# A change to a kernel

A Trainium2 kernel in raw Bass for eight cores. Each change is traced through the code before it is run; then its result is given, and at the end why.

## The inputs

From the reference program:

~~~python
kernel_name = 'mk_cond_resid_d1_seqx_r4_a0b8fd'
_drawn_inputs = setup_inputs
def setup_inputs(seed: int=0):
    np.random.seed(seed)
    _w = jnp.asarray
    def _rec_inputs():
        import jax
        import jax.numpy as jnp
        _rk = jax.random.key(seed)
        x = -0.000125 + 0.9999 * jax.random.normal(jax.random.fold_in(_rk, 1), (32, 256, 256), jnp.float32)
        _lenS = 256 - jax.random.randint(jax.random.fold_in(_rk, 7), (32,), 0, max(1, 256 // 4) + 1, jnp.int32)
        _lenS2 = 256 - jax.random.randint(jax.random.fold_in(_rk, 8), (32,), 0, max(1, 256 // 4) + 1, jnp.int32)
        cond_1024 = -0.00493535 + 1.00056 * jax.random.normal(jax.random.fold_in(_rk, 11), (32, 256), jnp.float32)
        return (x, cond_1024)
    x, cond_1024 = _rec_inputs()
    def _L0_cond_setup():
        import jax, jax.numpy as jnp
        import numpy as np
        import math
        N, T, D, H = (64, 128, 256, 256)
        key = jax.random.key(seed)
        k1, k2, k3, k4 = jax.random.split(key, 4)
        x = jax.random.normal(k1, (N, T, D), dtype=jnp.float32)
        h0 = jax.random.normal(k2, (N, H), dtype=jnp.float32)
        Wx = jax.random.normal(k3, (D, 4 * H), dtype=jnp.float32) / math.sqrt(D)
        Wh = jax.random.normal(k4, (H, 4 * H), dtype=jnp.float32) / math.sqrt(H)
        b = jnp.zeros((4 * H,), dtype=jnp.float32)
        return {'x': x, 'h0': h0, 'Wx': Wx, 'Wh': Wh, 'b': b}
    _L0_cond_all = _L0_cond_setup()
    _L0_cond_in = {k: v for k, v in _L0_cond_all.items() if k in ('Wx', 'Wh', 'b')}
    del _L0_cond_all
    return {'x': x, 'cond_1024': cond_1024, 'L0_cond_Wx': _L0_cond_in['Wx'], 'L0_cond_Wh': _L0_cond_in['Wh'], 'L0_cond_b': _L0_cond_in['b']}
def setup_inputs(seed=0):
    import zlib
    import numpy as np
    out = dict(_drawn_inputs(seed))
    spreads = {'L0_cond_b': (0.0, 0.1)}
    factors = {'cond_1024': 4.679}
    for name, (base, spread) in spreads.items():
        noise = np.random.default_rng([zlib.crc32(name.encode()), seed]).standard_normal(out[name].shape)
        drawn = base * np.exp(spread * noise) if base else spread * noise
        out[name] = jnp.asarray(drawn.astype(out[name].dtype))
    for name, factor in factors.items():
        out[name] = (out[name] * factor).astype(out[name].dtype)
    return out
~~~

## The kernel

This version passes the check below. Parts that the changes do not touch are left out, as marked.

~~~python
from contextlib import ExitStack, contextmanager
import concourse.bass as bass
from concourse import mybir
F32 = mybir.dt.float32
F16 = mybir.dt.float16
BF16 = mybir.dt.bfloat16
F32R = mybir.dt.float32r
I32 = mybir.dt.int32
ACT = mybir.ActivationFunctionType
ALU = mybir.AluOpType
AX_X = mybir.AxisListType.X
CORES = 8
P = 128
B, T, D, H = 32, 256, 256, 256
GATES = 4
ROWS = B // CORES
SEGMENTS = 16
SEG_LEN = T // SEGMENTS
COLS = SEGMENTS * ROWS
BLOCKS = H // P
REGIONS = GATES * BLOCKS
GATE_I, GATE_F, GATE_O, GATE_G = range(GATES)
ORDER = tuple((gate, m) for m in range(BLOCKS) for gate in (GATE_I, GATE_F, GATE_G)) + ((GATE_O, 0), (GATE_O, 1))
R_IFG = (range(0, 3), range(3, 6))
R_O = range(6, 8)
PARTS = 3
HALF = SEG_LEN // 2
BANKS = 8
GATE_BANKS = 3
TILE_BANKS = BANKS - GATE_BANKS
BANK = 512
WARM_ENTRY = 8
WARM_UP = 20
BRIDGE = (3, 8)
TOP_BANK = 1
H_SCALE = 2.0 ** 14
W_TOP = 2.0 ** 14
W_LEAST = 2.0 ** -20
EXPONENT = 0x7F800000
TOLERANCE = 2.0 ** -19
DELTA_LIMIT = 2.0 ** -10 * H_SCALE
DELTA_CHUNK = 4
DELTA_CHUNKS = SEG_LEN // DELTA_CHUNK
PLAN = [(HALF, SEG_LEN), (0, 3 * SEG_LEN // 4), (0, 0), (0, 0)]
GENERAL = [(0, 0)] * SEGMENTS
COARSE_STEP, DIRECT_STEP, DELTA_STEP, GENERAL_STEP = range(4)
# ... lines 47 to 49 left out
        self.kind = kind
# ... lines 51 to 61 left out
    for at, (n, place) in enumerate(flat):
        kind = GENERAL_STEP if general else COARSE_STEP if place < plan[n][1] else DELTA_STEP
# ... lines 64 to 66 left out
    for step, after in zip(steps, steps[1:]):
        step.fresh = after.kind in (COARSE_STEP, DIRECT_STEP)
    return steps
MAIN = steps_of(PLAN, 0, 0, False)
REST = steps_of(GENERAL, len(MAIN), len(PLAN), True)
ALL_FULL = next(s.t for s in MAIN if not s.coarse and s.place < HALF)
for s in MAIN[ALL_FULL:]:
    s.bank_set = (s.t - ALL_FULL) % 2
LAST_SWEEP = len(PLAN) - 1
EXACT = [s for s in MAIN + REST if not s.fresh]
for number, s in enumerate(EXACT):
    s.h_count = number + 1
HATS = [s for s in MAIN if not s.fresh and s.sweep < LAST_SWEEP]
# ... lines 80 to 82 left out
    s.hat_needed = max([u.hat_count for u in HATS if u.place == s.place and u.sweep < s.sweep], default=0)
FULL_FROM = {next(s.t for s in MAIN if not s.coarse): REGIONS,
             next(s.t for s in MAIN if not s.coarse and s.place < HALF): 2 * REGIONS}
WLO_PIECES = 8
WLO_AT = 4
W_PIECES = 2 * BLOCKS
CUT_BY_DVE = 2
COARSE, FULL = ([(half, r, full) for half in (1, 0) for r in range(REGIONS)] for full in (False, True))
TILES = COARSE + FULL
NUMBER = [(FULL if full else COARSE).index((half, r, full)) + 1 for half, r, full in TILES]
PRODUCTS = [(tile, kind, k) for tile in range(REGIONS, len(TILES)) for kind in (("hi", "lo", "cross") if TILES[tile][2] else ("hi",))
            for k in range(BLOCKS)]
STEP_PRODUCTS = [0,0]+[4]*4+[7]*9+[6]*5+[3]
assert sum(STEP_PRODUCTS) == len(PRODUCTS)
def products_of(t):
    before = sum(STEP_PRODUCTS[:t])
    return PRODUCTS[before:before + STEP_PRODUCTS[t]] if t < len(STEP_PRODUCTS) else []
def tiles_done(t, full):
    return [tile for tile, kind, k in (products_of(t - 1) if t > 0 else [])
            if TILES[tile][2] == full and k == BLOCKS - 1 and kind == ("cross" if full else "hi")]
WHOLE, FEW, REST_OF_HALF = slice(0, HALF), slice(0, HALF // 2), slice(HALF // 2, HALF)
COPIES = {"act": [(0, WHOLE), (1, WHOLE), (4, FEW), (2, WHOLE), (5, FEW), (7, FEW), (6, REST_OF_HALF), (5, REST_OF_HALF), (3, REST_OF_HALF)],
          "dve": [(3, FEW), (6, FEW), (7, REST_OF_HALF), (4, REST_OF_HALF)]}
FIRST_PRODUCTS = [(0, tile) for tile in range(5)] + [(1, 0), (1, 1), (1, 2), (0, 5), (1, 3), (0, 6), (1, 4), (0, 7), (1, 5), (1, 6), (1, 7)]
LATER_COARSE = [tile for tile in range(REGIONS, len(TILES)) if not TILES[tile][2]]
for tile in LATER_COARSE:
    COPIES["act" if NUMBER[tile] % 2 else "dve"].append((tile, WHOLE))
COARSE_FROM = {1: (range(REGIONS), FEW), HALF // 2: (range(REGIONS), REST_OF_HALF), HALF: (LATER_COARSE, WHOLE)}
STORE_ENDS = (4, 8, 12, 14, 15, 16)
def lstm_residual(nc, x, h0, Wx, Wh, bias, eye, out):
    ctx = ExitStack()
    with ctx:
        def sb(name, shape, dt=F32):
            return ctx.enter_context(nc.sbuf_tensor(name, shape, dt))
        def sem(name):
            return ctx.enter_context(nc.semaphore(name))
# ... lines 119 to 122 left out
        wh_hi = sb("wh_hi", [P, BLOCKS, REGIONS, P], F16)
        wh_lo = sb("wh_lo", [P, BLOCKS, REGIONS, P], F16)
        bias_sb = sb("bias_sb", [P, REGIONS])
# ... lines 126 to 142 left out
        x_sb = sb("x_sb", [P, SEG_LEN, BLOCKS, COLS])
        x_hi = sb("x_hi", [P, BLOCKS, SEG_LEN, COLS], F32R)
        x_lo = sb("x_lo", [P, BLOCKS, SEG_LEN, COLS], F32R)
# ... lines 146 to 149 left out
        h_hi = sb("h_hi", [P, BLOCKS, ROWS + COLS], F16)
        h_lo = sb("h_lo", [P, BLOCKS, ROWS + COLS], F16)
        h_hat = sb("h_hat", [P, SEG_LEN, BLOCKS, ROWS + COLS], F16)
        delta = sb("delta", [P, SEG_LEN, BLOCKS, ROWS + COLS], F16)
# ... lines 154 to 157 left out
        tanh_g = sb("tanh_g", [P, BLOCKS, COLS])
        sig_o = sb("sig_o", [P, BLOCKS, COLS])
# ... lines 160 to 167 left out
        table = sb("table", [1, 1])
        psum = ctx.enter_context(nc.psum_tensor("psum", [P, BANKS, BANK], F32))
# ... lines 170 to 172 left out
        s_bias = sem("bias_loaded")
# ... lines 174 to 176 left out
        s_zero = sem("states_zeroed")
# ... lines 178 to 189 left out
        s_xhi = [[sem(f"x_hi{half}{k}_ready") for k in range(BLOCKS)] for half in range(2)]
        s_xlo = [sem(f"x_lo{half}_ready") for half in range(2)]
        s_coarse_tile = sem("coarse_projection_in_psum")
# ... lines 193 to 198 left out
        s_tanh_g = [sem(f"tanh_g{m}_ready") for m in range(BLOCKS)]
        s_sig_if = [sem(f"sig_if{m}_ready") for m in range(BLOCKS)]
        s_sig_o = sem("sig_o_ready")
# ... lines 202 to 216 left out
        N_STORES = len(STORE_ENDS)
        def own(tile, m):
            return tile[:, m, ROWS:ROWS + COLS]
        def agrees_of(part):
            size = BLOCKS * (COLS - ROWS)
            return agrees[:, part * size:(part + 1) * size].rearrange("p (m c) -> p m c", m=BLOCKS)
        def gate_psum(s, bank):
            return psum[:, s.bank_set * GATE_BANKS + bank, 0:3 * COLS]
        def tile_psum(tile):
            bank = tile if tile < REGIONS else GATE_BANKS + tile % TILE_BANKS
            return psum[:, bank].rearrange("p (l c) -> p l c", c=COLS)
        def coarse_copied(engine, tiles, part):
            for by, copies in COPIES.items():
                counts = [n + 1 for n, (tile, piece) in enumerate(copies) if tile in tiles and piece.start < part.stop and part.start < piece.stop]
                if counts:
                    engine.wait_ge(s_coarse[by], counts[-1])
        def coarse_copy(tile, part):
            half, r, full = TILES[tile]
            return xw_coarse[:, places(half), r][:, part], tile_psum(tile)[:, part]
        def full_copied(engine, count):
            engine.wait_ge(s_xwlo, count)
        def places(half):
            return slice(half * HALF, (half + 1) * HALF)
        def gate_blocks(part):
            return slice(part * REGIONS // 2, (part + 1) * REGIONS // 2)
        opened = {}
        @contextmanager
        def general_path(engine, name):
            opened[name] = nc.cur_bb
            engine.br("main_" + name)
            with nc.body("general_" + name, valid_engines=[engine.engine]):
                yield
                engine.br("agreed_" + name)
            nc.switch_bb("main_" + name)
# ... lines 251 to 257 left out
        def _(sp):
            def store_all(y_before):
                start = 0
                for end in STORE_ENDS:
                    sp.wait_ge(s_y, y_before + end)
                    sp.dma_start(out[:, start:end], y_sb[:, start:end]).then_inc(s_stored, 16)
                    start = end
            with general_path(sp, "sp"):
                store_all(SEG_LEN)
                sp.wait_ge(s_stored, 16 * 2 * N_STORES)
            sp.dma_start(wx_raw[:, 0], Wx[:, 0]).then_inc(s_wx[0], 16)
            sp.dma_start(x_sb[:, places(1)], x[:, places(1)]).then_inc(s_x[1], 16)
            sp.dma_start(wx_raw[:, 1], Wx[:, 1]).then_inc(s_wx[1], 16)
            sp.dma_start(bias_sb[:, :], bias).then_inc(s_bias, 16)
            sp.dma_start(eye_sb[:, :], eye).then_inc(s_eye_in, 16)
            for k in range(BLOCKS):
                for part in range(2):
                    sp.dma_start(wh_raw[:, k, gate_blocks(part)], Wh[:, k, gate_blocks(part)]).then_inc(s_wh[k][part], 16)
            sp.dma_start(h0_sb[:, :], h0).then_inc(s_small, 16)
            sp.dma_start(x_sb[:, places(0)], x[:, places(0)]).then_inc(s_x[0], 16)
            store_all(0)
            leave_if_agreed(sp, "sp")
            sp.wait_ge(s_stored, 16 * N_STORES)
        @block.gpsimd
        def _(pool):
            def run(steps):
                for s in steps:
                    h_of = h_f32[s.sweep % 2][:, s.place]
                    if s.last:
                        pool.wait_ge(s_h[0], s.h_count)
                        pool.wait_ge(s_h[1], s.h_count)
                        nc.gpsimd.tensor_tensor(y_sb[:, s.place], h_of, x_sb[:, s.place], ALU.add).then_inc(s_y, 1)
            with general_path(pool, "pool"):
                pool.wait_ge(s_stored, 16 * N_STORES)
                run(REST)
            nc.gpsimd.memset(h_hi[:].bitcast(I32), 0).then_inc(s_zero, 1)
            nc.gpsimd.memset(h_lo[:].bitcast(I32), 0).then_inc(s_zero, 1)
            nc.gpsimd.memset(c[:], 0.0).then_inc(s_zero, 1)
            nc.gpsimd.memset(h_hat[:].bitcast(I32), 0).then_inc(s_zero, 1)
            nc.gpsimd.memset(delta[:].bitcast(I32), 0).then_inc(s_zero, 1)
            def rest_wx(k):
                pool.wait_ge(s_wxhi["dve"], k + 1)
                if k:
                    pool.wait_ge(s_wxhi["act"], 1)
                nc.gpsimd.tensor_tensor(wx_lo[:, k], wx_raw[:, k], wx_hi[:, k].bitcast(F32), ALU.subtract).then_inc(s_wxlo, 1)
            for k in range(BLOCKS):
                rest_wx(k)
            pool.wait_ge(s_x[0], 16)
            nc.gpsimd.tensor_copy(x_hi[:, 1, places(0)], x_sb[:, places(0), 1]).then_inc(s_xhi[0][1], 1)
            pool.wait_ge(s_small, 16)
            pool.wait_ge(s_scale, 5)
            nc.gpsimd.tensor_scalar(h0_scaled[:, :], h0_sb[:, :], w_unscale[:, 0:1], None, ALU.mult).then_inc(s_h0, 1)
            pool.wait_ge(s_h0, 1)
            nc.gpsimd.tensor_copy(h0_parts[:, 0], h0_scaled[:, :]).then_inc(s_h0, 1)
            pool.wait_ge(s_h0, 2)
            nc.gpsimd.tensor_tensor(h0_rest[:, :], h0_scaled[:, :], h0_parts[:, 0], ALU.subtract).then_inc(s_h0, 1)
            pool.wait_ge(s_h0, 3)
            nc.gpsimd.tensor_copy(h0_parts[:, 1], h0_rest[:, :]).then_inc(s_h0, 1)
            pool.wait_ge(s_h0, 4)
            nc.gpsimd.tensor_tensor(h0_parts[:, 2], h0_rest[:, :], h0_parts[:, 1], ALU.subtract).then_inc(s_h0, 1)
            last_opens = next(s.t for s in MAIN if s.sweep == LAST_SWEEP)
            run(MAIN[:last_opens])
            for m in range(BLOCKS):
                pool.wait_ge(s_c[m], last_opens)
                nc.gpsimd.tensor_copy(c_before[:, m], own(c, m)).then_inc(s_before, 1)
            run(MAIN[last_opens:])
            leave_if_agreed(pool, "pool")
            pool.nop()
        @block.scalar
        def _(act):
            act.wait_ge(s_ones, 1)
            nc.scalar.activation(table[:, :], ones[0:1, 0:1], ACT.Sigmoid)
            def cut_coarse(tile, part):
                r = TILES[tile][1]
                act.wait_ge(s_coarse_tile, NUMBER[tile])
                to, projection = coarse_copy(tile, part)
                nc.scalar.activation(to, projection, ACT.Identity, bias=bias_sb[:, r:r + 1]).then_inc(s_coarse["act"], 1)
            def first_gate(out, r, function):
                act.wait_ge(s_coarse_tile, r + 1)
                return nc.scalar.activation(out, tile_psum(r)[:, 0], function, bias=bias_sb[:, r:r + 1])
            def cut_tile(tile):
                half, r, full = TILES[tile]
                act.wait_ge(s_tile, NUMBER[tile])
                nc.scalar.activation(xw_hi[:, places(half), r], tile_psum(tile),
                                     ACT.Identity, bias=bias_sb[:, r:r + 1]).then_inc(s_xwhi, 1)
            unscale = act.alloc_register("unscale")
            def renew(s):
# ... lines 345 to 348 left out
            def run(steps):
                for s in steps:
                    t = s.t
                    for m in range(BLOCKS):
                        act.wait_ge(s_ifg[m], t)
                        nc.scalar.activation(sig_if[:, m].rearrange("p f c -> p (f c)"), gate_psum(s, m)[:, 0:2 * COLS],
                                             ACT.Sigmoid, scale=unscale).then_inc(s_sig_if[m], 1)
                        nc.scalar.activation(tanh_g[:, m], gate_psum(s, m)[:, 2 * COLS:3 * COLS], ACT.Tanh,
                                             scale=unscale).then_inc(s_tanh_g[m], 1)
                    act.wait_ge(s_o, t)
                    nc.scalar.activation(sig_o[:].rearrange("p m c -> p (m c)"), gate_psum(s, BLOCKS)[:, 0:2 * COLS],
                                         ACT.Sigmoid, scale=unscale).then_inc(s_sig_o, 1)
                    for m in range(BLOCKS):
                        act.wait_ge(s_c[m], t + 1)
                        nc.scalar.activation(tanh_c[:, m], own(c, m), ACT.Tanh).then_inc(s_tanh_c[m], 1)
                    if t > 1 and t <= len(MAIN) and MAIN[t - 1].hat_count:
                        renew(MAIN[t - 1])
                    if t == 1:
                        cut_coarse(6, REST_OF_HALF)
                        cut_coarse(5, REST_OF_HALF)
                    if t == 2:
                        cut_coarse(3, REST_OF_HALF)
                        nc.scalar.activation(eye_scaled[:, :], eye_sb[:, :], ACT.Copy, scale=full_scale[:, 0:1]).then_inc(s_eye, 1)
                    for tile in tiles_done(t, full=False):
                        if (tile, WHOLE) in COPIES["act"]:
                            cut_coarse(tile, WHOLE)
                    for tile in tiles_done(t, full=True):
                        cut_tile(tile)
            with general_path(act, "act"):
                run(REST)
            act.wait_ge(s_x[1], 16)
            nc.scalar.activation(x_hi[:, 1, places(1)], x_sb[:, places(1), 1], ACT.Copy).then_inc(s_xhi[1][1], 1)
            act.wait_ge(s_wx[1], 16)
            nc.scalar.activation(wx_hi[:, 1, gate_blocks(1)], wx_raw[:, 1, gate_blocks(1)], ACT.Copy).then_inc(s_wxhi["act"], 1)
            act.wait_ge(s_bias, 16)
            first_gate(sig_if[:, 0, 0], R_IFG[0][0], ACT.Sigmoid).then_inc(s_sig_if[0], 1)
            cut_coarse(0, WHOLE)
            first_gate(tanh_g[:, 0], R_IFG[0][2], ACT.Tanh).then_inc(s_tanh_g[0], 1)
            cut_coarse(1, WHOLE)
            first_gate(sig_if[:, 1, 0], R_IFG[1][0], ACT.Sigmoid).then_inc(s_sig_if[1], 1)
            first_gate(tanh_g[:, 1], R_IFG[1][2], ACT.Tanh).then_inc(s_tanh_g[1], 1)
            first_gate(sig_o[:, 0], R_O[0], ACT.Sigmoid)
            first_gate(sig_o[:, 1], R_O[1], ACT.Sigmoid).then_inc(s_sig_o, 1)
            cut_coarse(4, FEW)
            cut_coarse(2, WHOLE)
            for m in range(BLOCKS):
                act.wait_ge(s_c[m], 1)
                nc.scalar.activation(tanh_c[:, m], own(c, m), ACT.Tanh).then_inc(s_tanh_c[m], 1)
            cut_coarse(5, FEW)
            cut_coarse(7, FEW)
            act.wait_ge(s_scale, 3)
            nc.scalar.activation(wh_hi[:, 1, CUT_BY_DVE:], wh_raw[:, 1, CUT_BY_DVE:], ACT.Copy, scale=w_scale[:, 0:1]).then_inc(s_whi["act"], 1)
            act.wait_ge(s_scale, 6)
            act.reg_load(unscale, un_scale[0:1, 0:1].bitcast(I32))
# ... lines 403 to 406 left out
        def _(pe):
            def keep_warm(count):
                for _ in range(count):
                    nc.tensor.matmul(psum[:, 0], ones[:, 0:P], ones[:, :], start=True, stop=True, skip_group_check=True)
            def top_half(tile):
                return tile[:].bitcast(BF16).rearrange("p (n h) -> p h n", h=2)[:, 1]
            def product(to, weights, r, inputs, half, k, start=False):
                return nc.tensor.matmul(to, weights[:, k, r], inputs[:, k, places(half)], start=start, stop=False, skip_group_check=True)
            def take_bank(tile):
                before = tile - TILE_BANKS if tile >= REGIONS + TILE_BANKS else GATE_BANKS + tile % TILE_BANKS
                if TILES[before][2]:
                    full_copied(pe, NUMBER[before])
                else:
                    coarse_copied(pe, (before,), WHOLE)
            def high_product(tile, k):
                half, r, full = TILES[tile]
                pe.wait_ge(s_wxhi["dve"], k + 1)
                if k:
                    pe.wait_ge(s_wxhi["act"], 1)
                pe.wait_ge(s_xhi[half][k], 1)
                return product(tile_psum(tile), wx_hi, r, x_hi, half, k, start=(k == 0))
            def initial(tile, parts_and_weights):
                pe.wait_ge(s_h0, 2 + PARTS)
                for k in range(BLOCKS):
                    for parts, w in parts_and_weights:
                        for part in range(parts):
                            done = nc.tensor.matmul(tile_psum(tile)[:, 0, 0:ROWS], w[:, k, TILES[tile][1]],
                                                    h0_parts[:, part, k * ROWS:(k + 1) * ROWS], start=False, stop=False,
                                                    skip_group_check=True)
                return done
            def project(tile, kind, k):
                half, r, full = TILES[tile]
                if kind == "hi":
                    if k == 0:
                        take_bank(tile)
                    done = high_product(tile, k)
                elif kind == "lo":
                    pe.wait_ge(s_xlo[half], k + 1)
                    done = product(tile_psum(tile), wx_hi, r, x_lo, half, k)
                else:
                    pe.wait_ge(s_wxlo, k + 1)
                    done = product(tile_psum(tile), wx_lo, r, x_hi, half, k)
                if k == BLOCKS - 1 and kind == ("cross" if full else "hi"):
                    if half == 0 and not full:
                        done = initial(tile, ((1, wh_hi),))
                    elif half == 0:
                        pe.wait_ge(s_wlo, WLO_PIECES)
                        done = initial(tile, ((PARTS, wh_hi), (PARTS - 1, wh_lo)))
                    done.then_inc(s_tile if full else s_coarse_tile, 1)
            IFG0, IFG1, O = range(GATE_BANKS)
            def inject(s):
# ... lines 458 to 483 left out
            def recur(s, bank, k):
                if s.kind == DELTA_STEP:
                    return gates(s, bank, k, wh_hi, delta[:, (s.place - 1) % SEG_LEN])
                done = gates(s, bank, k, wh_hi, h_hat[:, (s.place - 1) % SEG_LEN])
                return done if s.coarse else gates(s, bank, k, wh_lo, h_hat[:, (s.place - 1) % SEG_LEN])
            def run(steps):
                for s in steps:
                    t = s.t
                    pe.wait_ge(s_hi[0], t)
                    recur(s, IFG0, 0)
                    pe.wait_ge(s_hi[1], t)
                    recur(s, IFG0, 1).then_inc(s_ifg[0], 1)
                    recur(s, IFG1, 0)
                    recur(s, IFG1, 1).then_inc(s_ifg[1], 1)
                    recur(s, O, 0)
                    recur(s, O, 1).then_inc(s_o, 1)
                    if t == 1:
                        pe.wait_ge(s_tanh_g[0], t + 1)
                        keep_warm(BRIDGE[0])
                    for tile, kind, k in products_of(t):
                        project(tile, kind, k)
                    if s is not MAIN[-1]:
                        inject(MAIN[t + 1])
# ... lines 507 to 509 left out
            def low(s, bank, k):
                return gates(s, bank, k, wh_hi, h_lo)
# ... lines 512 to 538 left out
            for k, tile in FIRST_PRODUCTS:
                done = high_product(tile, k)
                if k == BLOCKS - 1:
                    done.then_inc(s_coarse_tile, 1)
            coarse_copied(pe, (0, TOP_BANK), WHOLE)
            keep_warm(BRIDGE[0])
            pe.wait_ge(s_eye_in, 16)
            pe.wait_ge(s_wmax, W_PIECES + 3)
# ... lines 547 to 564 left out
        def _(dve):
            nc.vector.memset(ones[:, :], 1.0).then_inc(s_ones, 1)
            nc.vector.memset(w_max_of[:, W_PIECES:], W_LEAST).then_inc(s_wmax, 1)
            def copy_coarse(tile, part):
                r = TILES[tile][1]
                dve.wait_ge(s_coarse_tile, NUMBER[tile])
                to, projection = coarse_copy(tile, part)
                nc.vector.tensor_scalar(to, projection, bias_sb[:, r:r + 1], None, ALU.add).then_inc(s_coarse["dve"], 1)
            def rest_x(half, k):
                dve.wait_ge(s_xhi[half][k], 1)
                nc.vector.tensor_tensor(x_lo[:, k, places(half)], x_sb[:, places(half), k], x_hi[:, k, places(half)].bitcast(F32),
                                        ALU.subtract).then_inc(s_xlo[half], 1)
            def rest_wh(piece):
                k, part = divmod(piece, WLO_PIECES // BLOCKS)
                regions = slice(part * BLOCKS, (part + 1) * BLOCKS)
                dve.wait_ge(s_whi["dve"], BLOCKS)
                dve.wait_ge(s_whi["act"], 1)
                nc.vector.scalar_tensor_tensor(wh_lo[:, k, regions], wh_raw[:, k, regions], w_scale[:, 0:1], wh_hi[:, k, regions],
                                               ALU.mult, ALU.subtract).then_inc(s_wlo, 1)
            def rest_tile(tile):
                half, r, full = TILES[tile]
                dve.wait_ge(s_xwhi, NUMBER[tile])
                nc.vector.scalar_tensor_tensor(xw_lo[:, places(half), r], tile_psum(tile), bias_sb[:, r:r + 1],
                                               xw_hi[:, places(half), r].bitcast(F32), ALU.add, ALU.subtract).then_inc(s_xwlo, 1)
            def full_h(s, m):
                dve.wait_ge(s_tanh_c[m], s.t + 1)
# ... lines 591 to 593 left out
            def fresh_h(s, m):
                dve.wait_ge(s_tanh_c[m], s.t + 1)
                nc.vector.scalar_tensor_tensor(own(h_hat[:, s.place], m), sig_o[:, m], H_SCALE, tanh_c[:, m],
                                               ALU.mult, ALU.mult).then_inc(s_hi[m], 1)
# ... lines 598 to 616 left out
            def run(steps):
                for s in steps:
                    t = s.t
                    state = slice(0, COLS) if s.opens else slice(ROWS, ROWS + COLS)
                    I, F = range(2)
# ... lines 622 to 656 left out
                        delta_h(s, 1)
                    if s.last and (s.place % DELTA_CHUNK == DELTA_CHUNK - 1 or s.place == SEG_LEN - 2):
                        largest_delta(s)
                    if t == 1:
                        copy_coarse(7, REST_OF_HALF)
                        dve.wait_ge(s_x[0], 16)
                        nc.vector.tensor_copy(x_hi[:, 0, places(0)], x_sb[:, places(0), 0]).then_inc(s_xhi[0][0], 1)
                    if t == 2:
                        copy_coarse(4, REST_OF_HALF)
                        rest_x(0, 0)
                    if t == 3:
                        rest_x(0, 1)
                    if WLO_AT <= t < WLO_AT + WLO_PIECES:
                        rest_wh(t - WLO_AT)
                    for tile in tiles_done(t, full=False):
                        if (tile, WHOLE) in COPIES["dve"]:
                            copy_coarse(tile, WHOLE)
                    for tile in tiles_done(t - 1, full=True):
                        rest_tile(tile)
            end = MAIN[-1]
            with general_path(dve, "dve"):
# ... lines 678 to 688 left out
            def largest(k, part):
                dve.wait_ge(s_wh[k][part], 16)
                at = 2 * k + part
                nc.vector.tensor_reduce(w_max_of[:, at:at + 1], wh_raw[:, k, gate_blocks(part)].rearrange("p r n -> p (r n)"),
                                        AX_X, ALU.max, apply_absolute_value=True).then_inc(s_wmax, 1)
            def first_c(m):
                dve.wait_ge(s_sig_if[m], 1)
                dve.wait_ge(s_tanh_g[m], 1)
                nc.vector.tensor_tensor(own(c, m), sig_if[:, m, 0], tanh_g[:, m], ALU.mult).then_inc(s_c[m], 1)
            rest_x(1, 0)
            rest_x(1, 1)
            largest(0, 0)
            largest(0, 1)
            largest(1, 0)
            dve.wait_ge(s_zero, 5)
            first_c(0)
            largest(1, 1)
            dve.wait_ge(s_wmax, W_PIECES + 1)
            nc.vector.tensor_reduce(w_max[:, :], w_max_of[:, :], AX_X, ALU.max).then_inc(s_wmax, 1)
            dve.wait_ge(s_wmax, W_PIECES + 2)
            nc.vector.tensor_scalar(row_pow2[:, :].bitcast(I32), w_max[:, :].bitcast(I32), EXPONENT, None,
                                    ALU.bitwise_and).then_inc(s_wmax, 1)
            first_c(1)
            dve.wait_ge(s_row, 1)
            nc.vector.tensor_reduce(top_pow2[:, :], psum[0:1, TOP_BANK, 0:P], AX_X, ALU.max).then_inc(s_row_max, 1)
            dve.wait_ge(s_bias, 16)
            copy_coarse(3, FEW)
            dve.wait_ge(s_all_max, 1)
            nc.vector.tensor_copy(w_pow2[:, :], psum[:, TOP_BANK, P:P + 1]).then_inc(s_scale, 1)
            nc.vector.reciprocal(w_inv[:, :], psum[:, TOP_BANK, P:P + 1]).then_inc(s_scale, 1)
            dve.wait_ge(s_scale, 2)
            nc.vector.tensor_scalar(w_scale[:, :], w_inv[:, :], W_TOP, None, ALU.mult).then_inc(s_scale, 1)
# ... lines 721 to 725 left out
            nc.vector.tensor_scalar(eye_coarse[:, :], eye_sb[:, :], full_scale[:, 0:1], None, ALU.mult).then_inc(s_eye_coarse, 1)
            nc.vector.tensor_scalar(wh_hi[:, 0], wh_raw[:, 0], w_scale[:, 0:1], None, ALU.mult).then_inc(s_whi["dve"], 1)
            nc.vector.tensor_scalar(wh_hi[:, 1, :CUT_BY_DVE], wh_raw[:, 1, :CUT_BY_DVE], w_scale[:, 0:1], None,
                                    ALU.mult).then_inc(s_whi["dve"], 1)
            dve.wait_ge(s_sig_o, 1)
            copy_coarse(6, FEW)
            fresh_h(MAIN[0], 0)
            fresh_h(MAIN[0], 1)
            run(MAIN[1:])
# ... lines 735 to 758 left out
def core_program(nc, shapes):
    names = {n: nc.dram_tensor(n, shape, F32, kind="ExternalInput").ap() for n, shape in shapes.items()}
    y = nc.dram_tensor("y", [P, SEG_LEN, BLOCKS, COLS], F32, kind="ExternalOutput").ap()
# ... lines 762 to 773 left out
    bias = np.ascontiguousarray(np.asarray(L0_cond_b).reshape(GATES, BLOCKS, P)[g, m].T)
    eye = np.eye(P, dtype=np.float32)
    in_maps = []
    for core in range(CORES):
# ... lines 778 to 786 left out
    for core in range(CORES):
# ... lines 788 to 791 left out
~~~

## The check

Each version is built for the chip and then run in the instruction-level simulator with its race detector on. The run must end, and the outputs must be finite and agree with the reference within bounds. A version can fail by a data race, a semaphore race, a deadlock, NaN or inf, wrong values, a read of memory that it has not written, or a refusal by the build. The simulator fills memory that was never written with NaN and refuses most reads of bytes that still belong to an earlier tile.

## Change 1, to the kernel above

~~~diff
--- before.py
+++ after.py
@@ -27,11 +27,10 @@
 HALF = SEG_LEN // 2
 BANKS = 8
 GATE_BANKS = 3
-TILE_BANKS = BANKS - GATE_BANKS
 BANK = 512
 WARM_ENTRY = 8
-WARM_UP = 20
-BRIDGE = (3, 8)
+WARM_UP = 6
+BRIDGE = (3, 4)
 TOP_BANK = 1
 H_SCALE = 2.0 ** 14
 W_TOP = 2.0 ** 14
@@ -83,31 +82,63 @@
     s.hat_needed = max([u.hat_count for u in HATS if u.place == s.place and u.sweep < s.sweep], default=0)
 FULL_FROM = {next(s.t for s in MAIN if not s.coarse): REGIONS,
              next(s.t for s in MAIN if not s.coarse and s.place < HALF): 2 * REGIONS}
-WLO_PIECES = 8
-WLO_AT = 4
+WLO_PIECES = 4
 W_PIECES = 2 * BLOCKS
 CUT_BY_DVE = 2
-COARSE, FULL = ([(half, r, full) for half in (1, 0) for r in range(REGIONS)] for full in (False, True))
-TILES = COARSE + FULL
-NUMBER = [(FULL if full else COARSE).index((half, r, full)) + 1 for half, r, full in TILES]
-PRODUCTS = [(tile, kind, k) for tile in range(REGIONS, len(TILES)) for kind in (("hi", "lo", "cross") if TILES[tile][2] else ("hi",))
-            for k in range(BLOCKS)]
-STEP_PRODUCTS = [0,0]+[4]*4+[7]*9+[6]*5+[3]
-assert sum(STEP_PRODUCTS) == len(PRODUCTS)
+FIRST_ORDER = (1, 0, 5, 6, 7, 2, 3, 4)
+COARSE = [(1, r, False) for r in FIRST_ORDER] + [(0, r, False) for r in range(REGIONS)]
+FULL = [(1, r, True) for r in (5, 7, 0, 1, 2, 3, 4, 6)] + [(0, r, True) for r in (5, 6, 0, 1, 2, 3, 4, 7)]
+NUMBER = {tile: n + 1 for kind in (COARSE, FULL) for n, tile in enumerate(kind)}
+BANK_USERS = {
+    3: [(1, 3, False), (0, 1, False), (0, 4, False), (1, 0, True), (1, 3, True), (0, 0, True), (0, 7, True)],
+    4: [(1, 4, False), (0, 2, False), (0, 5, False), (0, 5, True), (0, 3, True)],
+    5: [(1, 5, False), (1, 5, True), (0, 6, False), (0, 6, True), (0, 4, True)],
+    6: [(1, 6, False), (0, 0, False), (0, 3, False), (0, 7, False), (1, 1, True), (1, 4, True), (0, 1, True)],
+    7: [(1, 7, False), (1, 7, True), (1, 2, True), (1, 6, True), (0, 2, True)],
+}
+BANK_OF = {tile: bank for bank, tiles in BANK_USERS.items() for tile in tiles}
+BANK_OF.update({(1, r, False): r for r in range(GATE_BANKS)})
+TILE_BEFORE = {after: tile for tiles in BANK_USERS.values() for tile, after in zip(tiles, tiles[1:])}
+KEPT = {after for after, tile in TILE_BEFORE.items() if after[2] and tile == (after[0], after[1], False)}
+def kinds_of(tile):
+    return ("lo", "cross") if tile in KEPT else ("hi", "lo", "cross") if tile[2] else ("hi",)
+def products(tile, *kinds):
+    return [(tile, kind, k) for kind in kinds or kinds_of(tile) for k in range(BLOCKS)]
+AHEAD = products((1, 5, True), "lo") + products((1, 7, True), "lo")
+PRODUCTS = products((1, 5, True), "cross")
+for r in range(3):
+    PRODUCTS += products((0, r, False))
+PRODUCTS += products((1, 7, True), "cross")
+for r in range(3, REGIONS):
+    PRODUCTS += products((0, r, False))
+PRODUCTS += products((1, 0, True)) + products((0, 5, True), "lo") + products((1, 1, True)) + products((0, 6, True), "lo")
+for r in (2, 3, 4):
+    PRODUCTS += products((1, r, True))
+PRODUCTS += products((0, 5, True), "cross") + products((1, 6, True)) + products((0, 6, True), "cross")
+for r in (0, 1, 2, 3, 4, 7):
+    PRODUCTS += products((0, r, True))
+STEP_PRODUCTS = [0, 2, 6, 2, 4, 4, 5, 5, 5, 3, 5, 5, 5, 5, 6, 6, 6, 7, 7, 6, 6]
+assert sum(STEP_PRODUCTS) == len(PRODUCTS), (sum(STEP_PRODUCTS), len(PRODUCTS))
 def products_of(t):
     before = sum(STEP_PRODUCTS[:t])
     return PRODUCTS[before:before + STEP_PRODUCTS[t]] if t < len(STEP_PRODUCTS) else []
-def tiles_done(t, full):
-    return [tile for tile, kind, k in (products_of(t - 1) if t > 0 else [])
-            if TILES[tile][2] == full and k == BLOCKS - 1 and kind == ("cross" if full else "hi")]
 WHOLE, FEW, REST_OF_HALF = slice(0, HALF), slice(0, HALF // 2), slice(HALF // 2, HALF)
-COPIES = {"act": [(0, WHOLE), (1, WHOLE), (4, FEW), (2, WHOLE), (5, FEW), (7, FEW), (6, REST_OF_HALF), (5, REST_OF_HALF), (3, REST_OF_HALF)],
-          "dve": [(3, FEW), (6, FEW), (7, REST_OF_HALF), (4, REST_OF_HALF)]}
-FIRST_PRODUCTS = [(0, tile) for tile in range(5)] + [(1, 0), (1, 1), (1, 2), (0, 5), (1, 3), (0, 6), (1, 4), (0, 7), (1, 5), (1, 6), (1, 7)]
-LATER_COARSE = [tile for tile in range(REGIONS, len(TILES)) if not TILES[tile][2]]
-for tile in LATER_COARSE:
-    COPIES["act" if NUMBER[tile] % 2 else "dve"].append((tile, WHOLE))
-COARSE_FROM = {1: (range(REGIONS), FEW), HALF // 2: (range(REGIONS), REST_OF_HALF), HALF: (LATER_COARSE, WHOLE)}
+COPIES = {"act": [((1, 1, False), WHOLE), ((1, 5, False), WHOLE), ((1, 6, False), WHOLE), ((1, 7, False), WHOLE), ((1, 2, False), WHOLE),
+                  ((1, 3, False), FEW), ((1, 3, False), REST_OF_HALF)] + [((0, r, False), WHOLE) for r in (0, 2, 3, 5, 7)],
+          "dve": [((1, 0, False), WHOLE), ((1, 4, False), FEW), ((1, 4, False), REST_OF_HALF)]
+                 + [((0, r, False), WHOLE) for r in (1, 4, 6)]}
+FIRST_PRODUCTS = ([(0, (1, r, False)) for r in (1, 0, 5, 6, 7)]
+                  + [(k, (1, r, False)) for k, r in ((1, 1), (1, 0), (1, 5), (0, 2), (1, 6), (0, 3), (1, 7), (0, 4), (1, 2), (1, 3), (1, 4))])
+COARSE_FROM = {1: (COARSE[:REGIONS], FEW), HALF // 2: (COARSE[:REGIONS], REST_OF_HALF), HALF: (COARSE[REGIONS:], WHOLE)}
+ACT_COPIES = {1: (1, 3, REST_OF_HALF), 3: (0, 0, WHOLE), 4: (0, 2, WHOLE), 5: (0, 3, WHOLE), 6: (0, 5, WHOLE), 7: (0, 7, WHOLE)}
+DVE_COPIES = {1: (1, 4, REST_OF_HALF), 3: (0, 1, WHOLE), 5: (0, 4, WHOLE), 6: (0, 6, WHOLE)}
+ACT_CUTS = {2: 1, 8: 1, 9: 1, 10: 1, 12: 1, 13: 1, 14: 1, 15: 1, 16: 1, 17: 1, 18: 1, 19: 1, 20: 2, 21: 2}
+DVE_RESTS = {4: 1, 9: 1, 10: 1, 11: 1, 13: 1, 14: 1, 15: 1, 16: 1, 17: 1, 18: 1, 19: 1, 20: 1, 21: 2, 22: 2}
+EYE_AT = 11
+WLO_AT = (2, 7, 8, 12)
+def full_tiles_at(table, t):
+    before = sum(n for at, n in table.items() if at < t)
+    return FULL[before:before + table.get(t, 0)]
 STORE_ENDS = (4, 8, 12, 14, 15, 16)
 def lstm_residual(nc, x, h0, Wx, Wh, bias, eye, out):
     ctx = ExitStack()
@@ -223,15 +254,14 @@
         def gate_psum(s, bank):
             return psum[:, s.bank_set * GATE_BANKS + bank, 0:3 * COLS]
         def tile_psum(tile):
-            bank = tile if tile < REGIONS else GATE_BANKS + tile % TILE_BANKS
-            return psum[:, bank].rearrange("p (l c) -> p l c", c=COLS)
+            return psum[:, BANK_OF[tile]].rearrange("p (l c) -> p l c", c=COLS)
         def coarse_copied(engine, tiles, part):
             for by, copies in COPIES.items():
                 counts = [n + 1 for n, (tile, piece) in enumerate(copies) if tile in tiles and piece.start < part.stop and part.start < piece.stop]
                 if counts:
                     engine.wait_ge(s_coarse[by], counts[-1])
         def coarse_copy(tile, part):
-            half, r, full = TILES[tile]
+            half, r, full = tile
             return xw_coarse[:, places(half), r][:, part], tile_psum(tile)[:, part]
         def full_copied(engine, count):
             engine.wait_ge(s_xwlo, count)
@@ -290,16 +320,22 @@
             with general_path(pool, "pool"):
                 pool.wait_ge(s_stored, 16 * N_STORES)
                 run(REST)
-            nc.gpsimd.memset(h_hi[:].bitcast(I32), 0).then_inc(s_zero, 1)
-            nc.gpsimd.memset(h_lo[:].bitcast(I32), 0).then_inc(s_zero, 1)
-            nc.gpsimd.memset(c[:], 0.0).then_inc(s_zero, 1)
-            nc.gpsimd.memset(h_hat[:].bitcast(I32), 0).then_inc(s_zero, 1)
-            nc.gpsimd.memset(delta[:].bitcast(I32), 0).then_inc(s_zero, 1)
+            nc.gpsimd.memset(h_hi[:].bitcast(I32)[:, :, 0:ROWS // 2], 0).then_inc(s_zero, 1)
+            nc.gpsimd.memset(h_lo[:].bitcast(I32)[:, :, 0:ROWS // 2], 0).then_inc(s_zero, 1)
+            nc.gpsimd.memset(c[:, :, 0:ROWS], 0.0).then_inc(s_zero, 1)
+            nc.gpsimd.memset(h_hat[:].bitcast(I32)[:, :, :, 0:ROWS // 2], 0).then_inc(s_zero, 1)
+            nc.gpsimd.memset(delta[:].bitcast(I32)[:, :, :, 0:ROWS // 2], 0).then_inc(s_zero, 1)
             def rest_wx(k):
                 pool.wait_ge(s_wxhi["dve"], k + 1)
                 if k:
                     pool.wait_ge(s_wxhi["act"], 1)
                 nc.gpsimd.tensor_tensor(wx_lo[:, k], wx_raw[:, k], wx_hi[:, k].bitcast(F32), ALU.subtract).then_inc(s_wxlo, 1)
+            def rest_x(half, k):
+                pool.wait_ge(s_xhi[half][k], 1)
+                nc.gpsimd.tensor_tensor(x_lo[:, k, places(half)], x_sb[:, places(half), k], x_hi[:, k, places(half)].bitcast(F32),
+                                        ALU.subtract).then_inc(s_xlo[half], 1)
+            rest_x(1, 0)
+            rest_x(1, 1)
             for k in range(BLOCKS):
                 rest_wx(k)
             pool.wait_ge(s_x[0], 16)
@@ -315,6 +351,8 @@
             nc.gpsimd.tensor_copy(h0_parts[:, 1], h0_rest[:, :]).then_inc(s_h0, 1)
             pool.wait_ge(s_h0, 4)
             nc.gpsimd.tensor_tensor(h0_parts[:, 2], h0_rest[:, :], h0_parts[:, 1], ALU.subtract).then_inc(s_h0, 1)
+            rest_x(0, 0)
+            rest_x(0, 1)
             last_opens = next(s.t for s in MAIN if s.sweep == LAST_SWEEP)
             run(MAIN[:last_opens])
             for m in range(BLOCKS):
@@ -327,16 +365,16 @@
         def _(act):
             act.wait_ge(s_ones, 1)
             nc.scalar.activation(table[:, :], ones[0:1, 0:1], ACT.Sigmoid)
-            def cut_coarse(tile, part):
-                r = TILES[tile][1]
+            def cut_coarse(half, r, part):
+                tile = (half, r, False)
                 act.wait_ge(s_coarse_tile, NUMBER[tile])
                 to, projection = coarse_copy(tile, part)
                 nc.scalar.activation(to, projection, ACT.Identity, bias=bias_sb[:, r:r + 1]).then_inc(s_coarse["act"], 1)
             def first_gate(out, r, function):
-                act.wait_ge(s_coarse_tile, r + 1)
-                return nc.scalar.activation(out, tile_psum(r)[:, 0], function, bias=bias_sb[:, r:r + 1])
+                act.wait_ge(s_coarse_tile, NUMBER[1, r, False])
+                return nc.scalar.activation(out, tile_psum((1, r, False))[:, 0], function, bias=bias_sb[:, r:r + 1])
             def cut_tile(tile):
-                half, r, full = TILES[tile]
+                half, r, full = tile
                 act.wait_ge(s_tile, NUMBER[tile])
                 nc.scalar.activation(xw_hi[:, places(half), r], tile_psum(tile),
                                      ACT.Identity, bias=bias_sb[:, r:r + 1]).then_inc(s_xwhi, 1)
@@ -363,16 +401,11 @@
                         nc.scalar.activation(tanh_c[:, m], own(c, m), ACT.Tanh).then_inc(s_tanh_c[m], 1)
                     if t > 1 and t <= len(MAIN) and MAIN[t - 1].hat_count:
                         renew(MAIN[t - 1])
-                    if t == 1:
-                        cut_coarse(6, REST_OF_HALF)
-                        cut_coarse(5, REST_OF_HALF)
-                    if t == 2:
-                        cut_coarse(3, REST_OF_HALF)
+                    if t in ACT_COPIES:
+                        cut_coarse(*ACT_COPIES[t])
+                    if t == EYE_AT:
                         nc.scalar.activation(eye_scaled[:, :], eye_sb[:, :], ACT.Copy, scale=full_scale[:, 0:1]).then_inc(s_eye, 1)
-                    for tile in tiles_done(t, full=False):
-                        if (tile, WHOLE) in COPIES["act"]:
-                            cut_coarse(tile, WHOLE)
-                    for tile in tiles_done(t, full=True):
+                    for tile in full_tiles_at(ACT_CUTS, t):
                         cut_tile(tile)
             with general_path(act, "act"):
                 run(REST)
@@ -381,21 +414,21 @@
             act.wait_ge(s_wx[1], 16)
             nc.scalar.activation(wx_hi[:, 1, gate_blocks(1)], wx_raw[:, 1, gate_blocks(1)], ACT.Copy).then_inc(s_wxhi["act"], 1)
             act.wait_ge(s_bias, 16)
+            cut_coarse(1, 1, WHOLE)
             first_gate(sig_if[:, 0, 0], R_IFG[0][0], ACT.Sigmoid).then_inc(s_sig_if[0], 1)
-            cut_coarse(0, WHOLE)
+            first_gate(tanh_g[:, 1], R_IFG[1][2], ACT.Tanh).then_inc(s_tanh_g[1], 1)
+            cut_coarse(1, 5, WHOLE)
+            first_gate(sig_o[:, 0], R_O[0], ACT.Sigmoid)
+            cut_coarse(1, 6, WHOLE)
+            first_gate(sig_o[:, 1], R_O[1], ACT.Sigmoid).then_inc(s_sig_o, 1)
+            cut_coarse(1, 7, WHOLE)
             first_gate(tanh_g[:, 0], R_IFG[0][2], ACT.Tanh).then_inc(s_tanh_g[0], 1)
-            cut_coarse(1, WHOLE)
             first_gate(sig_if[:, 1, 0], R_IFG[1][0], ACT.Sigmoid).then_inc(s_sig_if[1], 1)
-            first_gate(tanh_g[:, 1], R_IFG[1][2], ACT.Tanh).then_inc(s_tanh_g[1], 1)
-            first_gate(sig_o[:, 0], R_O[0], ACT.Sigmoid)
-            first_gate(sig_o[:, 1], R_O[1], ACT.Sigmoid).then_inc(s_sig_o, 1)
-            cut_coarse(4, FEW)
-            cut_coarse(2, WHOLE)
+            cut_coarse(1, 2, WHOLE)
+            cut_coarse(1, 3, FEW)
             for m in range(BLOCKS):
                 act.wait_ge(s_c[m], 1)
                 nc.scalar.activation(tanh_c[:, m], own(c, m), ACT.Tanh).then_inc(s_tanh_c[m], 1)
-            cut_coarse(5, FEW)
-            cut_coarse(7, FEW)
             act.wait_ge(s_scale, 3)
             nc.scalar.activation(wh_hi[:, 1, CUT_BY_DVE:], wh_raw[:, 1, CUT_BY_DVE:], ACT.Copy, scale=w_scale[:, 0:1]).then_inc(s_whi["act"], 1)
             act.wait_ge(s_scale, 6)
@@ -413,32 +446,32 @@
             def product(to, weights, r, inputs, half, k, start=False):
                 return nc.tensor.matmul(to, weights[:, k, r], inputs[:, k, places(half)], start=start, stop=False, skip_group_check=True)
             def take_bank(tile):
-                before = tile - TILE_BANKS if tile >= REGIONS + TILE_BANKS else GATE_BANKS + tile % TILE_BANKS
-                if TILES[before][2]:
+                before = TILE_BEFORE[tile]
+                if before[2]:
                     full_copied(pe, NUMBER[before])
                 else:
                     coarse_copied(pe, (before,), WHOLE)
             def high_product(tile, k):
-                half, r, full = TILES[tile]
+                half, r, full = tile
                 pe.wait_ge(s_wxhi["dve"], k + 1)
                 if k:
                     pe.wait_ge(s_wxhi["act"], 1)
                 pe.wait_ge(s_xhi[half][k], 1)
                 return product(tile_psum(tile), wx_hi, r, x_hi, half, k, start=(k == 0))
-            def initial(tile, parts_and_weights):
+            def initial(tile, weights_and_parts):
                 pe.wait_ge(s_h0, 2 + PARTS)
                 for k in range(BLOCKS):
-                    for parts, w in parts_and_weights:
-                        for part in range(parts):
-                            done = nc.tensor.matmul(tile_psum(tile)[:, 0, 0:ROWS], w[:, k, TILES[tile][1]],
+                    for w, parts in weights_and_parts:
+                        for part in parts:
+                            done = nc.tensor.matmul(tile_psum(tile)[:, 0, 0:ROWS], w[:, k, tile[1]],
                                                     h0_parts[:, part, k * ROWS:(k + 1) * ROWS], start=False, stop=False,
                                                     skip_group_check=True)
                 return done
             def project(tile, kind, k):
-                half, r, full = TILES[tile]
+                half, r, full = tile
+                if kind == kinds_of(tile)[0] and k == 0:
+                    take_bank(tile)
                 if kind == "hi":
-                    if k == 0:
-                        take_bank(tile)
                     done = high_product(tile, k)
                 elif kind == "lo":
                     pe.wait_ge(s_xlo[half], k + 1)
@@ -448,10 +481,10 @@
                     done = product(tile_psum(tile), wx_lo, r, x_hi, half, k)
                 if k == BLOCKS - 1 and kind == ("cross" if full else "hi"):
                     if half == 0 and not full:
-                        done = initial(tile, ((1, wh_hi),))
+                        done = initial(tile, ((wh_hi, range(1)),))
                     elif half == 0:
                         pe.wait_ge(s_wlo, WLO_PIECES)
-                        done = initial(tile, ((PARTS, wh_hi), (PARTS - 1, wh_lo)))
+                        done = initial(tile, ((wh_hi, range(tile in KEPT, PARTS)), (wh_lo, range(PARTS - 1))))
                     done.then_inc(s_tile if full else s_coarse_tile, 1)
             IFG0, IFG1, O = range(GATE_BANKS)
             def inject(s):
@@ -497,9 +530,6 @@
                     recur(s, IFG1, 1).then_inc(s_ifg[1], 1)
                     recur(s, O, 0)
                     recur(s, O, 1).then_inc(s_o, 1)
-                    if t == 1:
-                        pe.wait_ge(s_tanh_g[0], t + 1)
-                        keep_warm(BRIDGE[0])
                     for tile, kind, k in products_of(t):
                         project(tile, kind, k)
                     if s is not MAIN[-1]:
@@ -540,7 +570,9 @@
                 done = high_product(tile, k)
                 if k == BLOCKS - 1:
                     done.then_inc(s_coarse_tile, 1)
-            coarse_copied(pe, (0, TOP_BANK), WHOLE)
+            for tile, kind, k in AHEAD:
+                project(tile, kind, k)
+            coarse_copied(pe, ((1, TOP_BANK, False), (1, 0, False)), WHOLE)
             keep_warm(BRIDGE[0])
             pe.wait_ge(s_eye_in, 16)
             pe.wait_ge(s_wmax, W_PIECES + 3)
@@ -565,24 +597,20 @@
         def _(dve):
             nc.vector.memset(ones[:, :], 1.0).then_inc(s_ones, 1)
             nc.vector.memset(w_max_of[:, W_PIECES:], W_LEAST).then_inc(s_wmax, 1)
-            def copy_coarse(tile, part):
-                r = TILES[tile][1]
+            def copy_coarse(half, r, part):
+                tile = (half, r, False)
                 dve.wait_ge(s_coarse_tile, NUMBER[tile])
                 to, projection = coarse_copy(tile, part)
                 nc.vector.tensor_scalar(to, projection, bias_sb[:, r:r + 1], None, ALU.add).then_inc(s_coarse["dve"], 1)
-            def rest_x(half, k):
-                dve.wait_ge(s_xhi[half][k], 1)
-                nc.vector.tensor_tensor(x_lo[:, k, places(half)], x_sb[:, places(half), k], x_hi[:, k, places(half)].bitcast(F32),
-                                        ALU.subtract).then_inc(s_xlo[half], 1)
             def rest_wh(piece):
                 k, part = divmod(piece, WLO_PIECES // BLOCKS)
-                regions = slice(part * BLOCKS, (part + 1) * BLOCKS)
+                regions = slice(part * REGIONS * BLOCKS // WLO_PIECES, (part + 1) * REGIONS * BLOCKS // WLO_PIECES)
                 dve.wait_ge(s_whi["dve"], BLOCKS)
                 dve.wait_ge(s_whi["act"], 1)
                 nc.vector.scalar_tensor_tensor(wh_lo[:, k, regions], wh_raw[:, k, regions], w_scale[:, 0:1], wh_hi[:, k, regions],
                                                ALU.mult, ALU.subtract).then_inc(s_wlo, 1)
             def rest_tile(tile):
-                half, r, full = TILES[tile]
+                half, r, full = tile
                 dve.wait_ge(s_xwhi, NUMBER[tile])
                 nc.vector.scalar_tensor_tensor(xw_lo[:, places(half), r], tile_psum(tile), bias_sb[:, r:r + 1],
                                                xw_hi[:, places(half), r].bitcast(F32), ALU.add, ALU.subtract).then_inc(s_xwlo, 1)
@@ -657,21 +685,14 @@
                         delta_h(s, 1)
                     if s.last and (s.place % DELTA_CHUNK == DELTA_CHUNK - 1 or s.place == SEG_LEN - 2):
                         largest_delta(s)
+                    if t in DVE_COPIES:
+                        copy_coarse(*DVE_COPIES[t])
                     if t == 1:
-                        copy_coarse(7, REST_OF_HALF)
                         dve.wait_ge(s_x[0], 16)
                         nc.vector.tensor_copy(x_hi[:, 0, places(0)], x_sb[:, places(0), 0]).then_inc(s_xhi[0][0], 1)
-                    if t == 2:
-                        copy_coarse(4, REST_OF_HALF)
-                        rest_x(0, 0)
-                    if t == 3:
-                        rest_x(0, 1)
-                    if WLO_AT <= t < WLO_AT + WLO_PIECES:
-                        rest_wh(t - WLO_AT)
-                    for tile in tiles_done(t, full=False):
-                        if (tile, WHOLE) in COPIES["dve"]:
-                            copy_coarse(tile, WHOLE)
-                    for tile in tiles_done(t - 1, full=True):
+                    if t in WLO_AT:
+                        rest_wh(WLO_AT.index(t))
+                    for tile in full_tiles_at(DVE_RESTS, t):
                         rest_tile(tile)
             end = MAIN[-1]
             with general_path(dve, "dve"):
@@ -695,24 +716,22 @@
                 dve.wait_ge(s_sig_if[m], 1)
                 dve.wait_ge(s_tanh_g[m], 1)
                 nc.vector.tensor_tensor(own(c, m), sig_if[:, m, 0], tanh_g[:, m], ALU.mult).then_inc(s_c[m], 1)
-            rest_x(1, 0)
-            rest_x(1, 1)
-            largest(0, 0)
-            largest(0, 1)
-            largest(1, 0)
-            dve.wait_ge(s_zero, 5)
-            first_c(0)
-            largest(1, 1)
+            dve.wait_ge(s_bias, 16)
+            copy_coarse(1, 0, WHOLE)
+            for k in range(BLOCKS):
+                for part in range(2):
+                    largest(k, part)
             dve.wait_ge(s_wmax, W_PIECES + 1)
             nc.vector.tensor_reduce(w_max[:, :], w_max_of[:, :], AX_X, ALU.max).then_inc(s_wmax, 1)
             dve.wait_ge(s_wmax, W_PIECES + 2)
             nc.vector.tensor_scalar(row_pow2[:, :].bitcast(I32), w_max[:, :].bitcast(I32), EXPONENT, None,
                                     ALU.bitwise_and).then_inc(s_wmax, 1)
-            first_c(1)
+            dve.wait_ge(s_zero, 5)
+            first_c(0)
             dve.wait_ge(s_row, 1)
             nc.vector.tensor_reduce(top_pow2[:, :], psum[0:1, TOP_BANK, 0:P], AX_X, ALU.max).then_inc(s_row_max, 1)
-            dve.wait_ge(s_bias, 16)
-            copy_coarse(3, FEW)
+            first_c(1)
+            copy_coarse(1, 4, FEW)
             dve.wait_ge(s_all_max, 1)
             nc.vector.tensor_copy(w_pow2[:, :], psum[:, TOP_BANK, P:P + 1]).then_inc(s_scale, 1)
             nc.vector.reciprocal(w_inv[:, :], psum[:, TOP_BANK, P:P + 1]).then_inc(s_scale, 1)
@@ -728,7 +747,6 @@
             nc.vector.tensor_scalar(wh_hi[:, 1, :CUT_BY_DVE], wh_raw[:, 1, :CUT_BY_DVE], w_scale[:, 0:1], None,
                                     ALU.mult).then_inc(s_whi["dve"], 1)
             dve.wait_ge(s_sig_o, 1)
-            copy_coarse(6, FEW)
             fresh_h(MAIN[0], 0)
             fresh_h(MAIN[0], 1)
             run(MAIN[1:])
~~~

### Trace

1. The diff, in order.
- Constants: `TILE_BANKS` goes, `WARM_UP` and `BRIDGE` shrink, `WLO_PIECES` becomes 4.
- Tiles become tuples; `BANK_USERS`, `TILE_BEFORE`, `KEPT` and `AHEAD` are new, and `PRODUCTS` and `STEP_PRODUCTS` are rewritten. PSUM banks 3 to 7.
- `COPIES`, `FIRST_PRODUCTS` and the tables of copies, cuts and rests per step: `s_coarse`, `s_xwhi`, `s_xwlo`.
- Pool: the memsets cover only the first `ROWS` columns, and `rest_x` arrives from DVE (`s_xlo`).
- ACT: first gates and copies are reordered; the eye moves to step 11.
- PE: kept tiles, `AHEAD`, no bridge at t = 1.
- DVE: bank 0 is copied early, and the `first_c` calls move.

2. Coarse numbering. `COARSE` gives r = 1,0,5,6,7,2,3,4 the numbers 1 to 8. The k = 1 entries of `FIRST_PRODUCTS` come in that order, each after its k = 0. Each bank starts with `start=(k == 0)`. The later coarse tiles (0,0) to (0,7) finish as 9 to 16. Numbers match increments.

3. Full numbering. Completions: (1,5), (1,7), (1,0), (1,1), (1,2), (1,3), (1,4), then (0,5), then (1,6), then (0,6). But `FULL` has (1,6) as 8 and (0,5) as 9. Can `cut_tile((1,6))` read an unfinished bank after `wait_ge(s_tile, 8)`? Cumulative products are t1 2, t2 8, t3 10, t4 14, t5 18, t6 23, t7 28, t8 33, t9 36, t10 41, t11 46, t12 51, t13 56, t14 62, t15 68, t16 74, t17 81, t18 88, t19 94, t20 100. The cross products of (0,5) are 55 and 56, step 13; (1,6) is 57 to 62, step 14. `ACT_CUTS` places the eighth cut at t = 15, after ACT has waited for `s_ifg` and `s_o` at 15. Those increments follow step 14's products on PE, and the Trainium skill (TensorE page) states that matmuls complete in program order. The swapped numbers do no harm.

4. The sum: 36 through t = 9, 56 through 13, 74 through 16, 100 at 20. The list has 20+6+2+6+2+18+2+6+2+36 = 100. The assertion holds.

5. Can a bank wait deadlock? A PE wait inside step t must be met by ACT or DVE work of step t or earlier. (0,0) needs (1,6), copied before the loop. (0,1) and (0,2) at t2 need the halves copied at t1. (0,3) and (0,4) at t4 need the t3 copies. (0,5) at t5 needs ACT's t4 copy; (0,6) at t5 needs rest 1 at t4. (0,7) at t6 needs t5; full (1,0) at t6 needs DVE's t5 copy. Kept (0,5) at t7 needs t6; (1,1) at t8 needs t7; kept (0,6) at t9 needs t6. Full (1,2) t10 needs rest 2 at t9; (1,3) t11 rest 3 at t10; (1,4) t12 rest 4 at t11; (1,6) t14 rest 5 at t13; (0,0) t15 rest 6 at t14; (0,1) t16 rest 7 at t15; (0,2) t17 rest 8 at t16; (0,3) t18 rest 9 at t17; (0,4) t19 rest 10 at t18; (0,7) t20 rest 11 at t19. Every wait has its producer.

6. Cuts against completion: (1,5) done t1, cut t2; (1,0) t7/t9; (1,1) t9/t10; (1,2) t11/t12; (1,4) t13/t14; (0,5) cut t16; (0,6) t15/t17; (0,3) t18/t20; (0,7) t20/t21. Each rest falls at a later step than its cut. Eight rests exist by t16, before entry 20; sixteen by t22, before 24. Banks 3 to 5 are therefore free for the second gate set.

7. Do the positions in `COPIES` match program order? ACT: 1,5,6,7,2,3-few,3-rest, then (0,0),(0,2),(0,3),(0,5),(0,7) at t 3 to 7. DVE: 0,4-few,4-rest,(0,1),(0,4),(0,6). They match, and the 12 and 6 needed for entry 8 are reached by t7.

8. Kept tiles. (1,5), (1,7), (0,5) and (0,6) add `lo` and `cross` without a start, so the high product stays. Half 0 already holds `h0_parts` 0 times `wh_hi`; `range(tile in KEPT, PARTS)` adds parts 1 and 2 only. The sum contains each term once. `wh_lo` has four pieces of four regions, `WLO_AT` ends at 12, and its first use is t13.

9. `AHEAD` writes banks 5 and 7 while ACT still has first gates. The gates of r = 5 and r = 7 precede the cuts of those banks, and `take_bank` waits for act counts 2 and 4. Then `keep_warm` writes bank 0, read by ACT's gate r = 0 after its first copy. The direct wait asks only act count 1, which would not cover that gate; the earlier act count 4 does. DVE's reader is covered by dve count 1.

10. ACT and DVE on bank 0. `copy_coarse(1, 0, WHOLE)` on DVE and `first_gate(sig_if[:, 0, 0], ...)` on ACT both wait for coarse number 2, and no semaphore orders one against the other. Both are reads, so no value can be raced in memory order. The Trainium skill (PSUM page) says two engines reading one bank and quadrant together still collide on the chip. ACT first copies bank 1 for several hundred nanoseconds, while DVE's 512-element copy may still run, so overlap is plausible. Whether the simulator's detector counts read against read does not follow from the printed lines. This stays open.

11. Shrunk memsets. `ROWS // 2` int32 words are four fp16 columns, as needed. `first_c` writes the own columns of `c`; `fresh_h` writes places 8 to 15 of `h_hat` in sweep 0 and 0 to 11 in sweep 1. Place 15 is written at t7, before place 0 reads it at t8. Delta of place 12 is due from the non-fresh step t20 before t21 reads it; `delta_h` is left out. `h_hi` and `h_lo` own columns matter on the general path, whose opening is left out.

12. `rest_x` on Pool: half 1 is gated by `s_xhi[1]`, half 0 by DVE's copy at t1, and Pool waited for `s_x[0]`. The `lo` of (0,5) is at t7, with no cycle. All operands are SBUF, legal for Pool. All increments of `s_xlo` now come from one engine.

13. The removed bridge took a wait on `s_tanh_g[0]` with it. It guarded only its own writes to bank 0 at t1; `inject` must guard its gate banks at every other step, its lines left out. DVE's prologue reaches `s_wmax` 7 before `s_row` is awaited, so PE gets on. `eye_scaled` at t11 precedes the first full injection, at step 19.

14. Forecast: the schedule is consistent and a pass is likelier. The riskiest write, `keep_warm` into bank 0, is closed by the act count 4 taken in `AHEAD`. The leading remaining risk is the unordered pair of bank 0 reads, which would show as a bank conflict.

Verdict before the run: it passes the check (chance of passing: 71 in 100).

### Result

The version failed with a data race.

~~~text
PsumBankConflict: PSUM bank conflict (core 0): Activation READ(psum) and the earlier DVE READ(psum) both use PSUM bank 0, partitions 0-31, and nothing orders them: the earlier instruction is DVE instruction #6 and engine Activation is only synchronized with DVE instructions through #5.
Prior Instruction I-30024 : DVE TensorScalarPtr wait:S[coarse_projection_in_psum]>=2 out=[dt.float16@xw_coarse_set+4096:[[8192, 128], [512, 8], [1, 64]]] in=[dt.float32@psum_set:[[4096, 128], [1, 512]], dt.float32@bias_sb_set:[[8, 128], [1, 1]]] op0=AluOpType.add reverse0=False op1=AluOpType.bypass reverse1=False apply_transpose=False is_tensor_scalar_addr=False is_scalar_tensor_tensor=False is_tensor_tensor_scan=False negate_second_output=False  update:S[xw_coarse_by_dve]++1
Current Instruction I-3320 : ACT Activation wait:S[coarse_projection_in_psum]>=2 out=[dt.float32@sig_if_set:[[256, 128], [1, 64]]] in=[dt.float32@psum_set:[[4096, 128], [1, 64]], dt.float32@bias_sb_set:[[8, 128], [1, 1]], 1, 0] func=ActivationFunctionType.Sigmoid  update:S[sig_if0_ready]++1
~~~

## Trying a fix

Step 10 found this pair: DVE instruction #6 is `copy_coarse(1, 0, WHOLE)`, the Activation is `first_gate(sig_if[:, 0, 0], ...)`, and both wait only for `coarse_projection_in_psum` >= 2 on bank 0. A repair must make ACT wait for the DVE read, counted by `xw_coarse_by_dve`.

~~~diff
--- before.py
+++ after.py
@@ -416,4 +416,5 @@
             act.wait_ge(s_bias, 16)
             cut_coarse(1, 1, WHOLE)
+            act.wait_ge(s_coarse["dve"], 1)
             first_gate(sig_if[:, 0, 0], R_IFG[0][0], ACT.Sigmoid).then_inc(s_sig_if[0], 1)
             first_gate(tanh_g[:, 1], R_IFG[1][2], ACT.Tanh).then_inc(s_tanh_g[1], 1)
~~~

DVE's first coarse increment is that bank 0 copy, so count 1 orders the gate after it. The copy needs only the bias and two coarse tiles, so no cycle arises. Later DVE increments follow the counted one. The other first gates read banks 5, 6, 7, 2 and 3, and DVE's early copy of tile 4 reads bank 4, which no first gate uses. Left-out lines, such as `inject`, and the shrunk memsets remain the risk. Chance of passing: 83 in 100.

The patched version passed the check.

The run confirms that this pair needed an order; the patched version was not run on a chip. The added wait cures the fault, giving up the overlap of ACT's gate with DVE's copy. "A repair must make ACT wait for the DVE read" is false: DVE waiting for `s_sig_if[0]`, with no cycle, would order them too.

## Why change 1 failed

The rule comes from the PSUM page: two engines that touch one bank and quadrant must be ordered, reads against reads included.

In the kernel before the change ACT did both reads, `first_gate` and then `cut_coarse(0, WHOLE)`, in one strict FIFO queue.

A chip can be harmed: the page measured that overlapping reads by ScalarE and VectorE raise `PSUM_COLLISION`, with wrong data. Overlap is plausible here, not measured.

The trace in hindsight. Step 10 had the exact pair, both waits and the PSUM page's rule, then wrote "Whether the simulator's detector counts read against read does not follow" and left it open. The statement of the check does not name read pairs, but the page counts them as collisions. "Both are reads, so no value can be raced in memory order" is true of memory order only and gives no safety: the page says colliding readers mostly get wrong data. Step 14 named the pair as the leading risk and still forecast a pass at 71 in 100.

Step 9's "DVE's reader is covered by dve count 1" holds for PE's `keep_warm` only, not for ACT's gate. The patched version makes ACT wait for that same count.

The bookkeeping of steps 2, 3 and 6 holds: the cross products of (0,5) are 55 and 56 and end step 13, and (1,4) ends with product 54 at t13, before its cut at t14.

To carry over. When a change hands one of several readers of a PSUM bank to another engine, look for a wait between that reader and each reader left behind. Two reads of one bank and quadrant by different engines, with nothing that orders them, are already a conflict; one semaphore value that releases both does not order them.
